# A change to a kernel

A Trainium2 kernel in Tile for eight cores. Each change is traced through the code before it is run; then its result is given, and at the end why.

## The inputs

From the reference program:

~~~python
kernel_name = 'mk_conv_seq_d2_conv_nhwc256_95fdbd'
~~~

The reference program's inputs, by name, type and shape, before any split over the cores:

~~~text
x: bfloat16 [4, 64, 256, 256]
L0_conv_z: bfloat16 [1, 256, 33]
L0_conv_Xw1: bfloat16 [33, 64]
L0_conv_Xb1: bfloat16 [64]
L0_conv_Xw2: bfloat16 [64, 64]
L0_conv_Xb2: bfloat16 [64]
L0_conv_Xw3: bfloat16 [64, 64]
L0_conv_Xb3: bfloat16 [64]
L0_conv_Xwo: bfloat16 [64, 64]
L0_conv_Xfreq: bfloat16 [1, 64]
L0_conv_Yw1: bfloat16 [33, 64]
L0_conv_Yb1: bfloat16 [64]
L0_conv_Yw2: bfloat16 [64, 64]
L0_conv_Yb2: bfloat16 [64]
L0_conv_Yw3: bfloat16 [64, 64]
L0_conv_Yb3: bfloat16 [64]
L0_conv_Ywo: bfloat16 [64, 64]
L0_conv_Yfreq: bfloat16 [1, 64]
L0_conv_bias: bfloat16 [64]
~~~

## The kernel

This version passes the check below.

~~~python
import math
import numpy as np
import ml_dtypes
import concourse.bass as bass
from concourse import mybir
from concourse.libnrt import PhysicalAddress, get_dma_mask_from_physical, logical_to_physical_core_id
BF = mybir.dt.bfloat16
F32 = mybir.dt.float32
ALU = mybir.AluOpType
ACT = mybir.ActivationFunctionType
POOL = mybir.EngineType.Pool
B, C, H, W = 4, 64, 256, 256
NCH = 8
NSAMP = -(-B * H * W // 9)
OFF = [4 * b % 9 for b in range(B)]
PW = 1160
IX = 136
MAGIC = 12582912.0
ROWS = 4096
def input_shard_spec():
    ax = ("core_a", "core_b", "hbm")
    return {
        "x": (None, ax, None, None),
        "L0_conv_Xwo": (None, ax),
        "L0_conv_Ywo": (None, ax),
        "L0_conv_bias": (ax,),
    }
def _decay_table():
    t = np.linspace(0.0, 1.0, 256).astype(np.float32)
    deltas = np.linspace(math.log(0.01) / 1.5, math.log(0.01) / 0.3, 64).astype(np.float32)
    d = np.exp(-t[None, :] * np.abs(deltas)[:, None]).astype(np.float32)
    tab = np.zeros((8, 16, 256), np.float32)
    for r in range(8):
        tab[r, 0:8] = d[8 * r:8 * r + 8] / 512.0
        tab[r, 8:16] = d[8 * r:8 * r + 8]
    return tab.reshape(128, 256)
def rev(ap, start, n):
    return bass.AP(ap.tensor, ap.offset + start, [list(ap.ap[0]), [-1, n]])
def kernel(tc, ins, outs):
    nc = tc.nc
    out = outs[0]
    x = ins["x"]
    L = lambda n: ins["L0_conv_" + n]
    dec_d = nc.inline_tensor(_decay_table(), name="decay_tab")
    idb_d = nc.inline_tensor(np.eye(128, dtype=np.float32).astype(ml_dtypes.bfloat16), name="ident_b")
    idf_np = np.zeros((64, 3, 64), np.float32)
    idf_np[:, 0] = np.eye(64)
    idf_np[:, 1] = 1.5 * np.eye(64)
    idf_np[:, 2] = 0.01 * np.eye(64)
    idf_d = nc.inline_tensor(idf_np.reshape(64, 192), name="ident_f")
    yd = [nc.dram_tensor(f"yd{b}", [NCH, H * W], BF) for b in range(B)]
    pid = nc.sync.partition_id()
    keep = tc.sbuf_pool(name="keep", bufs=1)
    keepp = keep.__enter__()
    X = [keepp.tile([128, ROWS], BF, name=f"X{b}") for b in range(B)]
    O = X
    BD = keepp.tile([128, 128], BF, name="BD")
    nb = keepp.tile([128, 1], F32, name="nb")
    psA = tc.psum_pool(name="psA", bufs=2)
    psa = psA.__enter__()
    convc = tc.sbuf_pool(name="conv", bufs=1)
    cp = convc.__enter__()
    xs = [cp.tile([128, NCH, 2, 256], BF, name=f"xs{b}") for b in range(B)]
    A = [cp.tile([128, 2, PW], BF, name=f"A{c}") for c in range(NCH)]
    TX = [cp.tile([128, 256], BF, name=f"TX{c}") for c in range(NCH)]
    TY = [cp.tile([128, 392], BF, name=f"TY{c}") for c in range(NCH)]
    XS = cp.tile([128, 9, NCH, 29], BF, name="XS")
    Cs = cp.tile([128, 8, NCH, 36], BF, name="Cs")
    Z = cp.tile([128, 9, NCH, 36], BF, name="Z")
    idx = cp.tile([128, 432], BF, name="idx")
    idb = idx[:, IX:IX + 128]
    DB = cp.tile([128, NCH, 128], BF, name="DB")
    idf = cp.tile([64, 3, 64], F32, name="idf")
    z_sb = cp.tile([128, 2, 33], BF, name="z_sb")
    zT = cp.tile([33, 256], BF, name="zT")
    W1 = cp.tile([33, 128], BF, name="W1")
    W23b = cp.tile([128, 2, 64], BF, name="W23b")
    WOb = cp.tile([128, 8], BF, name="WOb")
    W2 = cp.tile([128, 128], F32, name="W2")
    W3 = cp.tile([128, 128], F32, name="W3")
    WO = cp.tile([128, 16], F32, name="WO")
    brow = cp.tile([1, 3, 128], BF, name="brow")
    ones1 = cp.tile([1, 128], BF, name="ones1")
    fqb = cp.tile([128, 1], BF, name="fqb")
    fq = cp.tile([128, 1], F32, name="fq")
    biasb = cp.tile([1, 8], BF, name="biasb")
    biasc = cp.tile([128, 8], F32, name="biasc")
    dec = cp.tile([16, 256], F32, name="dec")
    hrev = cp.tile([16, 512], BF, name="hrev")
    G = cp.tile([64, 65], F32, name="G")
    Gall = cp.tile([64, 8, 65], F32, name="Gall")
    ones64 = cp.tile([64, 128], F32, name="ones64")
    sy, sc, gp = nc.sync, nc.scalar, nc.gpsimd
    zd = L("z") if len(L("z").shape) == 2 else L("z")[0]
    sy.dma_start(out=z_sb[:], in_=zd.rearrange("(a p) e -> p a e", p=128))
    sc.dma_start(out=idb, in_=idb_d[:, :])
    sy.dma_start(out=W1[:, 0:64], in_=L("Xw1")[:, :])
    sc.dma_start(out=W1[:, 64:128], in_=L("Yw1")[:, :])
    for l in range(3):
        for k, n in enumerate("XY"):
            gp.dma_start(out=brow[0:1, l, 64 * k:64 * k + 64], in_=L(f"{n}b{l + 1}")[None, :])
    sy.dma_start(out=fqb[0:64, :], in_=L("Xfreq").rearrange("a f -> f a"))
    sc.dma_start(out=fqb[64:128, :], in_=L("Yfreq").rearrange("a f -> f a"))
    def load_x(b, h):
        sy.dma_start(out=xs[b][:, 4 * h:4 * h + 4], in_=x[b, 4 * h:4 * h + 4].rearrange("c (k p) w -> p (c k) w", p=128))
    sc.dma_start(out=W23b[0:64, 0, :], in_=L("Xw2")[:, :])
    sc.dma_start(out=W23b[64:128, 0, :], in_=L("Yw2")[:, :])
    load_x(0, 0)
    sc.dma_start(out=W23b[0:64, 1, :], in_=L("Xw3")[:, :])
    sc.dma_start(out=W23b[64:128, 1, :], in_=L("Yw3")[:, :])
    load_x(1, 0)
    sc.dma_start(out=WOb[0:64, :], in_=L("Xwo")[:, :])
    sc.dma_start(out=WOb[64:128, :], in_=L("Ywo")[:, :])
    gp.dma_start(out=biasb[:], in_=L("bias")[None, :])
    sy.dma_start(out=dec[:], in_=dec_d[bass.ds(pid * 16, 16), :])
    load_x(2, 0)
    load_x(3, 0)
    nc.vector.memset(ones1[:], 1.0)
    nc.vector.memset(W2[:], 0.0)
    nc.vector.memset(W3[:], 0.0)
    nc.vector.memset(WO[:], 0.0)
    gp.memset(hrev[:, 256:512], 0.0)
    gp.memset(idx[:, 0:IX], 0.0)
    gp.memset(idx[:, IX + 128:432], 0.0)
    gp.memset(Z[:, 8, :, :], 1.0)
    gp.memset(Cs[:, 7, :, :], 0.0)
    for c in range(NCH):
        gp.memset(TY[c][:, 0:8], 0.0)
        gp.memset(TY[c][:, 264:392], 0.0)
        for k in range(2):
            a = A[c][:, k, :]
            gp.memset(bass.AP(a.tensor, a.offset + 256, [list(a.ap[0]), [288, 4], [1, 40]]), 0.0)
    gp.memset(ones64[:], 1.0)
    with tc.sbuf_pool(name="mlp", bufs=2) as mp:
        pz = psa.tile([33, 256], BF, name="pz", tag="m")
        for a in range(2):
            nc.tensor.transpose(pz[:, 128 * a:128 * a + 128], z_sb[:, a, :], idb)
        nc.vector.tensor_copy(zT[:], pz[:])
        nc.vector.tensor_scalar(fq[:], fqb[:], 1.0 / (2.0 * math.pi), None, ALU.mult)
        def widen(l):
            for k in range(2):
                p = slice(64 * k, 64 * k + 64)
                if l < 2:
                    nc.vector.tensor_copy((W2, W3)[l][p, p], W23b[p, l, :])
                else:
                    nc.vector.tensor_copy(WO[p, 8 * k:8 * k + 8], WOb[p, :])
        hprev = [zT[:, 0:128], zT[:, 128:256]]
        for l, Wl in enumerate((W1, W2, W3)):
            pms = []
            for f in range(2):
                pm = psa.tile([128, 128], F32, name="pm", tag="m")
                nc.tensor.matmul(pm[:], brow[0:1, l, :], ones1[:], start=True, stop=False)
                nc.tensor.matmul(pm[:], Wl[:], hprev[f], start=False, stop=True)
                pms.append(pm)
            hn = []
            for f in range(2):
                pm = pms[f]
                t = mp.tile([128, 128], F32, name="t", tag=f"t{f}")
                u = mp.tile([128, 128], F32, name="u", tag=f"u{f}")
                nf = mp.tile([128, 128], F32, name="nf", tag=f"nf{f}")
                h = mp.tile([128, 128], F32, name="h", tag=f"h{f}")
                nc.vector.tensor_scalar(t[:], pm[:], fq[:], MAGIC, ALU.mult, ALU.add)
                nc.scalar.activation(u[:], pm[:], ACT.Identity, scale=fq[:])
                nc.vector.scalar_tensor_tensor(nf[:], t[:], MAGIC, u[:], ALU.subtract, ALU.subtract)
                nc.scalar.activation(h[:], nf[:], ACT.Sin, scale=-6.283185)
                hn.append(h[:])
            hprev = hn
            widen(l)
        po = psa.tile([16, 256], F32, name="po", tag="m")
        for f in range(2):
            nc.tensor.matmul(po[:, 128 * f:128 * f + 128], WO[:], hprev[f], start=True, stop=True)
        nc.vector.tensor_tensor(rev(hrev[:, :], 255, 256), po[:], dec[:], ALU.mult)
    def strip_src(row):
        s = hrev[row:row + 1, :]
        return bass.AP(s.tensor, s.offset, [list(s.ap[0]), [1, 128], [1, 256]])
    def strip_x(c):
        sy.dma_start(out=TX[c][:], in_=strip_src(c))
    def strip_y(c):
        sy.dma_start(out=TY[c][:, 8:264], in_=strip_src(8 + c))
    strip_x(0)
    strip_x(1)
    strip_y(0)
    for c in range(2, NCH):
        strip_x(c)
        strip_y(c - 1)
        if c < 6:
            load_x(c - 2, 1)
    strip_y(NCH - 1)
    sy.dma_start(out=idf[:], in_=idf_d[:, :].rearrange("p (a s) -> p a s", a=3))
    pb = psa.tile([128, 8], F32, name="pb", tag="m")
    nc.tensor.matmul(pb[:], ones1[:], biasb[:], start=True, stop=True)
    nc.vector.tensor_copy(biasc[:], pb[:])
    for c in range(1, NCH, 2):
        gp.tensor_scalar(DB[:, c, :], idb, biasc[:, c:c + 1], None, ALU.mult)
    def sampled_x(h):
        for t in range(3):
            px = psa.tile([128, 3, 4, 29], F32, name="px", tag="c")
            for u in range(3):
                s = 3 * t + u
                for hc in range(2):
                    for b in range(B):
                        j = IX + (2 * s) % 9 - OFF[b] - 128 * hc
                        xv = xs[b][:, 4 * h, hc, :]
                        src = bass.AP(xv.tensor, xv.offset + s, [list(xv.ap[0]), [512, 4], [9, 29 if s < 4 else 28]])
                        o = px[32 * b:32 * b + 32, u, :, 0:29 if s < 4 else 28]
                        nc.tensor.matmul(o, idx[:, j:j + 280:9], src, start=(hc == 0), stop=(hc == 1))
            bb = biasc[:, 4 * h:4 * h + 4]
            for s0, s1, n in ((3 * t, min(3 * t + 3, 4), 29), (max(3 * t, 4), 3 * t + 3, 28)):
                if s1 <= s0:
                    continue
                bv = bass.AP(bb.tensor, bb.offset, [list(bb.ap[0]), [0, s1 - s0], [1, 4], [0, n]])
                nc.vector.tensor_tensor(XS[:, s0:s1, 4 * h:4 * h + 4, 0:n], px[:, s0 - 3 * t:s1 - 3 * t, :, 0:n], bv, ALU.mult)
    gp.memset(XS[:, 4:9, :, 28], 0.0)
    def stage1(c, b):
        p1 = psa.tile([128, 2, 256], F32, name="p1", tag=("s1", "s2")[b % 2])
        for wc in range(2):
            nc.tensor.matmul(p1[:, wc, :], xs[b][:, c, 0, 128 * wc:128 * wc + 128], rev(TX[c][:, :], 255, 256), start=True, stop=False)
            nc.tensor.matmul(p1[:, wc, 128:256], xs[b][:, c, 1, 128 * wc:128 * wc + 128], rev(TX[c][:, :], 255, 128), start=False, stop=True)
        o = 288 * b + OFF[b]
        if b == 3:
            nc.vector.tensor_copy(A[c][:, :, o:o + 256], p1[:])
        else:
            nc.scalar.copy(A[c][:, :, o:o + 256], p1[:])
    def sampled(c):
        pc = psa.tile([128, 9, 29], F32, name="pc", tag="c")
        ty = TY[c][:, :]
        for s in range(9):
            r = (2 * s) % 9
            for wc in range(2):
                i0 = 14 * wc
                src = bass.AP(ty.tensor, ty.offset + 8 + 255 + 128 * wc - s - 9 * i0, [list(ty.ap[0]), [-9, 29 - i0]])
                nc.tensor.matmul(pc[:, s, i0:29], A[c][:, wc, r:r + 9 * 127 + 1:9], src, start=(wc == 0), stop=(wc == 1))
        dst = Cs[:, 0:7, c, :].rearrange("p d (s i) -> p d s i", i=4)
        a = pc[:, :, 0:28].rearrange("p s (d i) -> p d s i", i=4)
        v = XS[:, :, c, 0:28].rearrange("p s (d i) -> p d s i", i=4)
        nc.vector.tensor_tensor(dst, a, v, ALU.add)
        nc.vector.tensor_tensor(Cs[:, 7, c, 0:33:4], pc[:, :, 28], XS[:, :, c, 28], ALU.add)
    sampled_x(0)
    for c in range(NCH):
        for b in range(B):
            stage1(c, b)
        if c == 3:
            sampled_x(1)
        if c > 0:
            sampled(c - 1)
    sampled(NCH - 1)
    def bulk1(b, c):
        p2 = psa.tile([128, 2, 256], F32, name="p2", tag=("s1", "s2")[c % 2])
        o = 288 * b + OFF[b]
        for e in range(2):
            nc.tensor.matmul(p2[:, e, :], A[c][:, 0, o + 128 * e:o + 128 * e + 128], rev(TY[c][:, :], 8 + 255, 256), start=True, stop=False)
            if c % 2:
                nc.tensor.matmul(p2[:, e, :], DB[:, c, :], xs[b][:, c, e], start=False, stop=False)
            nc.tensor.matmul(p2[:, e, 128:256], A[c][:, 1, o + 128 * e:o + 128 * e + 128], rev(TY[c][:, :], 8 + 255, 128), start=False, stop=True)
        y = yp.tile([128, 2, 256], BF, name="y", tag="y")
        if c % 2:
            nc.scalar.copy(y[:], p2[:])
        else:
            nc.vector.scalar_tensor_tensor(y[:], xs[b][:, c], biasc[:, c:c + 1], p2[:], ALU.mult, ALU.add)
        sy.dma_start(out=yd[b][c].rearrange("(e p w) -> p e w", e=2, w=256), in_=y[:])
    def bulk(b, c0=0, c1=NCH):
        for c in range(c0, c1):
            bulk1(b, c)
    yp_c = tc.sbuf_pool(name="yp", bufs=8)
    yp = yp_c.__enter__()
    np_c = tc.sbuf_pool(name="nsp", bufs=2)
    npl = np_c.__enter__()
    with tc.collective(replica_groups=[list(range(8))], shared_outs=[Z[:], Gall[:]] + [t[:] for t in X], sems=6) as cc:
        inc = cc.remote_dma_broadcast_einops(Z[:, 0:8], Cs[:], remote_sem=cc.sems[0], rearrange="R p S c j -> S p R c j")
        cc.wait_inc(cc.sems[0], inc, acquire=[Z[:]])
        def send_bulk(b):
            i = cc.remote_dma_broadcast_einops(X[b][:], yd[b][:, :], remote_sem=cc.sems[2 + b], rearrange="R c (S q f) -> S (q R c) f", sizes={"q": 2, "f": ROWS})
            cc.wait_inc(cc.sems[2 + b], i, acquire=[X[b][:]])
        bulk(0)
        pg = psa.tile([64, 72], F32, name="pg", tag="c")
        for j in range(36):
            nc.tensor.matmul(pg[:], Z[:, 0:8, :, j].rearrange("p r c -> p (r c)"), Z[:, 0:9, :, j].rearrange("p r c -> p (r c)"), start=(j == 0), stop=(j == 35))
        nc.scalar.copy(G[:], pg[:, 0:65])
        inc = cc.remote_dma_broadcast_einops(Gall[:], G[:], remote_sem=cc.sems[1], repeat="R p f -> S p R f")
        cc.wait_inc(cc.sems[1], inc, acquire=[Gall[:]])
        send_bulk(0)
        bulk(1)
        send_bulk(1)
        bulk(2)
        send_bulk(2)
        with tc.high_priority():
            gs = npl.tile([64, 65], F32, name="gs", tag="gs")
            nc.vector.tensor_reduce(gs[:], Gall[:].rearrange("p r f -> p f r"), mybir.AxisListType.X, ALU.add)
            cov = npl.tile([64, 64], F32, name="cov", tag="cov")
            nc.vector.scalar_tensor_tensor(cov[:], gs[:, 0:64], 1.0 / NSAMP, idf[:, 2, :], ALU.mult, ALU.add)
            mean = npl.tile([64, 1], F32, name="mean", tag="mean")
            nc.vector.tensor_scalar(mean[:], gs[:, 64:65], 1.0 / NSAMP, None, ALU.mult)
            sq = npl.tile([64, 64], F32, name="sq", tag="sq")
            rss = npl.tile([64, 1], F32, name="rss", tag="rss")
            nc.vector.scalar_tensor_tensor(sq[:], cov[:], 1.0, cov[:], ALU.mult, ALU.mult, accum_out=rss[:])
            pn = psa.tile([128, 1], F32, name="pn", tag="m")
            nc.tensor.matmul(pn[:], ones64[:], rss[:], start=True, stop=True)
            nrm = npl.tile([128, 2], F32, name="nrm", tag="nrm")
            inv = npl.tile([128, 2], F32, name="inv", tag="inv")
            nc.scalar.activation(nrm[:, 0:1], pn[:], ACT.Sqrt)
            nc.vector.reciprocal(inv[:, 0:1], nrm[:, 0:1])
            nc.scalar.activation(nrm[:, 1:2], nrm[:, 0:1], ACT.Sqrt)
            nc.vector.reciprocal(inv[:, 1:2], nrm[:, 1:2])
            Wt = npl.tile([64, 128], F32, name="Wt", tag="Wt")
            nc.vector.tensor_scalar(Wt[:, 0:64], cov[:], inv[0:64, 0:1], -0.5, ALU.mult, ALU.mult)
            Wn = npl.tile([64, 128], F32, name="Wn", tag="Wt")
            nc.vector.tensor_tensor(Wn[:, 64:128], Wt[:, 0:64], idf[:, 1, :], ALU.add)
            pw = psa.tile([64, 64], F32, name="pw0", tag="m")
            nc.tensor.matmul(pw[:], Wn[:, 64:128], Wt[:, 0:64], start=True, stop=True)
            nc.scalar.copy(Wn[:, 0:64], pw[:])
            Wt = Wn
            for it in range(1, 5):
                pT = psa.tile([64, 64], F32, name="pT", tag="m")
                nc.tensor.matmul(pT[:], idf[:, 1, :], idf[:, 0, :], start=True, stop=False)
                nc.tensor.matmul(pT[:], Wt[:, 64:128], Wt[:, 0:64], start=False, stop=True)
                T = npl.tile([64, 2, 64], F32, name="T", tag="T")
                if it < 4:
                    nc.scalar.copy(T[:, 0, :], pT[:])
                    pw = psa.tile([64, 128], F32, name="pw", tag="m")
                    nc.tensor.matmul(pw[:], T[:, 0, :], Wt[:], start=True, stop=True)
                    Wt = npl.tile([64, 128], F32, name="Wt2", tag="Wt")
                    nc.scalar.copy(Wt[:], pw[:])
                else:
                    nc.scalar.copy(T[:, 0, :], pT[:])
                    nc.vector.tensor_copy(T[:, 1, :], pT[:])
                    pw = psa.tile([128, 64], F32, name="pD", tag="m")
                    nc.tensor.matmul(pw[:], T[:].rearrange("p a f -> p (a f)"), Wt[:, 64:128], start=True, stop=True)
            Df = npl.tile([64, 2, 64], F32, name="Df", tag="Df")
            nc.vector.memset(BD[:], 0.0)
            nc.vector.tensor_scalar(BD[0:64, 0:64], pw[0:64, :], inv[0:64, 1:2], None, ALU.mult)
            nc.scalar.mul(BD[64:128, 64:128], pw[64:128, :], inv[64:128, 1:2])
            for a in range(2):
                nc.vector.tensor_scalar(Df[:, a, :], pw[0:64, :], inv[0:64, 1:2], None, ALU.mult)
            pnb = psa.tile([128, 1], F32, name="pnb", tag="m")
            nc.tensor.matmul(pnb[:], Df[:].rearrange("p a f -> p (a f)"), mean[:], start=True, stop=True)
            nc.scalar.mul(nb[:], pnb[:], -1.0)
        bulk(3)
        send_bulk(3)
    np_c.__exit__(None, None, None)
    yp_c.__exit__(None, None, None)
    convc.__exit__(None, None, None)
    def apply(b):
        for k in range(8):
            pa = psa.tile([128, 512], F32, name="pa", tag=("s1", "s2")[k % 2])
            nc.tensor.matmul(pa[:], BD[:], X[b][:, 512 * k:512 * k + 512], start=True, stop=True)
            o = O[b][:, 512 * k:512 * k + 512]
            if k % 2 == 0:
                nc.scalar.activation(o, pa[:], ACT.Identity, bias=nb[:])
            else:
                nc.vector.tensor_scalar(o, pa[:], nb[:], None, ALU.add)
    ov = out.rearrange("b c h w -> b c (h w)")
    def store(r, b, tile):
        for q in range(2):
            o = (32 * r + 16 * q) * W
            sy.dma_start(out=ov[b, :, o:o + ROWS], in_=tile[64 * q:64 * q + 64, :])
    for b in range(B):
        apply(b)
        with tc.If(pid == 0):
            store(0, b, O[b])
    with tc.sbuf_pool(name="slots", bufs=1) as slp:
        slot = [[slp.tile([128, ROWS], BF, name=f"sl{k}_{b}") for b in range(B)] for k in range(5)]
        slot += [[nc.dram_tensor(f"sd{k}_{b}", [128, ROWS], BF) for b in range(B)] for k in range(2)]
        def gather(pairs):
            outs_ = [slot[k][b][:] for _, k in pairs for b in range(B)]
            with tc.collective(replica_groups=[list(range(8))], shared_outs=outs_, sems=len(outs_)) as g:
                for arm in tc.SwitchCoreId([POOL], n=256):
                    base = arm.logical - arm.logical % 8
                    rank = arm.logical % 8
                    phys = [logical_to_physical_core_id(base + r, arm.node_id_4, trn_type="TRN2") for r in range(8)]
                    dpa = PhysicalAddress.from_phys(phys[0])
                    mask = [get_dma_mask_from_physical(phys[r], phys[0]) for r in range(8)]
                    mine = [k for r, k in pairs if r == rank]
                    for n_, (r, k) in enumerate(pairs):
                        if r != rank:
                            continue
                        for b in range(B):
                            g.remote_dma(slot[k][b][:], O[b][:], remote_sem=g.sems[n_ * B + b], pid=dpa.pnc, routing_id=dpa.rid, dma_engine_mask=mask[r])
                    if not mine:
                        g.wait_entry_barrier(synchronizes=[nb[:]])
                    if rank == 0:
                        for n_, (r, k) in enumerate(pairs):
                            for b in range(B):
                                g.wait_inc(g.sems[n_ * B + b], bin(mask[r]).count("1"), acquire=[slot[k][b][:]])
            with tc.If(pid == 0):
                for b in range(B):
                    for r, k in pairs:
                        store(r, b, slot[k][b])
        gather([(1, 0), (2, 1), (3, 2), (4, 3), (5, 4), (6, 5), (7, 6)])
    psA.__exit__(None, None, None)
    keep.__exit__(None, None, None)
~~~

## The check

Each version is built for the chip and then run in the instruction-level simulator with its race detector on. The run must end, and the outputs must be finite and agree with the reference within bounds. A version can fail by a data race, a semaphore race, a deadlock, NaN or inf, wrong values, a read of memory that it has not written, or a refusal by the build. The simulator fills memory that was never written with NaN and refuses most reads of bytes that still belong to an earlier tile. Tile gives a tile its slot at its first write; tiles of one tag take their slots in the order in which the code first writes them, while other ready work may be reordered; a deadlock over slots is found when the kernel is built.

## Change 1, to the kernel above

~~~diff
--- before.py
+++ after.py
@@ -63,8 +63,8 @@
     xs = [cp.tile([128, NCH, 2, 256], BF, name=f"xs{b}") for b in range(B)]
     A = [cp.tile([128, 2, PW], BF, name=f"A{c}") for c in range(NCH)]
     TX = [cp.tile([128, 256], BF, name=f"TX{c}") for c in range(NCH)]
-    TY = [cp.tile([128, 392], BF, name=f"TY{c}") for c in range(NCH)]
-    XS = cp.tile([128, 9, NCH, 29], BF, name="XS")
+    TY = [cp.tile([128, 424], BF, name=f"TY{c}") for c in range(NCH)]
+    XS = cp.tile([128, 9, NCH, 32], BF, name="XS")
     Cs = cp.tile([128, 8, NCH, 36], BF, name="Cs")
     Z = cp.tile([128, 9, NCH, 36], BF, name="Z")
     idx = cp.tile([128, 432], BF, name="idx")
@@ -90,6 +90,8 @@
     G = cp.tile([64, 65], F32, name="G")
     Gall = cp.tile([64, 8, 65], F32, name="Gall")
     ones64 = cp.tile([64, 128], F32, name="ones64")
+    sched = tc.manual_schedule()
+    sched.__enter__()
     sy, sc, gp = nc.sync, nc.scalar, nc.gpsimd
     zd = L("z") if len(L("z").shape) == 2 else L("z")[0]
     sy.dma_start(out=z_sb[:], in_=zd.rearrange("(a p) e -> p a e", p=128))
@@ -116,21 +118,25 @@
     load_x(2, 0)
     load_x(3, 0)
     nc.vector.memset(ones1[:], 1.0)
+    warm = cp.tile([1, 8], F32, name="warm")
+    nc.scalar.activation(warm[:], ones1[0:1, 0:8], ACT.Sin)
     nc.vector.memset(W2[:], 0.0)
     nc.vector.memset(W3[:], 0.0)
     nc.vector.memset(WO[:], 0.0)
-    gp.memset(hrev[:, 256:512], 0.0)
     gp.memset(idx[:, 0:IX], 0.0)
     gp.memset(idx[:, IX + 128:432], 0.0)
-    gp.memset(Z[:, 8, :, :], 1.0)
-    gp.memset(Cs[:, 7, :, :], 0.0)
+    gp.memset(hrev[:, 256:512], 0.0)
+    gp.memset(XS[:, :, :, 29:32], 0.0)
+    gp.memset(XS[:, 4:9, :, 0], 0.0)
     for c in range(NCH):
         gp.memset(TY[c][:, 0:8], 0.0)
-        gp.memset(TY[c][:, 264:392], 0.0)
+        gp.memset(TY[c][:, 264:424], 0.0)
         for k in range(2):
             a = A[c][:, k, :]
             gp.memset(bass.AP(a.tensor, a.offset + 256, [list(a.ap[0]), [288, 4], [1, 40]]), 0.0)
+    gp.memset(Z[:, 8, :, :], 1.0)
     gp.memset(ones64[:], 1.0)
+    gp.memset(BD[:], 0.0)
     with tc.sbuf_pool(name="mlp", bufs=2) as mp:
         pz = psa.tile([33, 256], BF, name="pz", tag="m")
         for a in range(2):
@@ -152,15 +158,14 @@
                 nc.tensor.matmul(pm[:], brow[0:1, l, :], ones1[:], start=True, stop=False)
                 nc.tensor.matmul(pm[:], Wl[:], hprev[f], start=False, stop=True)
                 pms.append(pm)
-            hn = []
+            hn, ts, us, nfs = [], [], [], []
             for f in range(2):
-                pm = pms[f]
                 t = mp.tile([128, 128], F32, name="t", tag=f"t{f}")
                 u = mp.tile([128, 128], F32, name="u", tag=f"u{f}")
+                nc.vector.tensor_scalar(t[:], pms[f][:], fq[:], MAGIC, ALU.mult, ALU.add)
+                nc.scalar.activation(u[:], pms[f][:], ACT.Identity, scale=fq[:])
                 nf = mp.tile([128, 128], F32, name="nf", tag=f"nf{f}")
                 h = mp.tile([128, 128], F32, name="h", tag=f"h{f}")
-                nc.vector.tensor_scalar(t[:], pm[:], fq[:], MAGIC, ALU.mult, ALU.add)
-                nc.scalar.activation(u[:], pm[:], ACT.Identity, scale=fq[:])
                 nc.vector.scalar_tensor_tensor(nf[:], t[:], MAGIC, u[:], ALU.subtract, ALU.subtract)
                 nc.scalar.activation(h[:], nf[:], ACT.Sin, scale=-6.283185)
                 hn.append(h[:])
@@ -173,68 +178,72 @@
     def strip_src(row):
         s = hrev[row:row + 1, :]
         return bass.AP(s.tensor, s.offset, [list(s.ap[0]), [1, 128], [1, 256]])
-    def strip_x(c):
+    def strips(c):
         sy.dma_start(out=TX[c][:], in_=strip_src(c))
-    def strip_y(c):
-        sy.dma_start(out=TY[c][:, 8:264], in_=strip_src(8 + c))
-    strip_x(0)
-    strip_x(1)
-    strip_y(0)
-    for c in range(2, NCH):
-        strip_x(c)
-        strip_y(c - 1)
-        if c < 6:
-            load_x(c - 2, 1)
-    strip_y(NCH - 1)
+        gp.dma_start(out=TY[c][:, 8:264], in_=strip_src(8 + c))
+    load_x(0, 1)
+    strips(0)
+    strips(1)
+    for c in range(2, 5):
+        load_x(c - 1, 1)
+        strips(c)
+    for c in range(5, NCH):
+        strips(c)
     sy.dma_start(out=idf[:], in_=idf_d[:, :].rearrange("p (a s) -> p a s", a=3))
     pb = psa.tile([128, 8], F32, name="pb", tag="m")
     nc.tensor.matmul(pb[:], ones1[:], biasb[:], start=True, stop=True)
     nc.vector.tensor_copy(biasc[:], pb[:])
-    for c in range(1, NCH, 2):
+    for c in range(NCH):
         gp.tensor_scalar(DB[:, c, :], idb, biasc[:, c:c + 1], None, ALU.mult)
     def sampled_x(h):
         for t in range(3):
-            px = psa.tile([128, 3, 4, 29], F32, name="px", tag="c")
+            px = psa.tile([128, 3, 4, 32], F32, name="px", tag="c")
             for u in range(3):
                 s = 3 * t + u
+                i0 = 0 if s < 4 else 1
                 for hc in range(2):
                     for b in range(B):
                         j = IX + (2 * s) % 9 - OFF[b] - 128 * hc
                         xv = xs[b][:, 4 * h, hc, :]
-                        src = bass.AP(xv.tensor, xv.offset + s, [list(xv.ap[0]), [512, 4], [9, 29 if s < 4 else 28]])
-                        o = px[32 * b:32 * b + 32, u, :, 0:29 if s < 4 else 28]
-                        nc.tensor.matmul(o, idx[:, j:j + 280:9], src, start=(hc == 0), stop=(hc == 1))
+                        src = bass.AP(xv.tensor, xv.offset + s + 252 - 9 * i0, [list(xv.ap[0]), [512, 4], [-9, 29 - i0]])
+                        nc.tensor.matmul(px[32 * b:32 * b + 32, u, :, i0:29], idx[:, j:j + 280:9], src, start=(hc == 0), stop=(hc == 1))
             bb = biasc[:, 4 * h:4 * h + 4]
-            for s0, s1, n in ((3 * t, min(3 * t + 3, 4), 29), (max(3 * t, 4), 3 * t + 3, 28)):
+            for s0, s1, i0 in ((3 * t, min(3 * t + 3, 4), 0), (max(3 * t, 4), 3 * t + 3, 1)):
                 if s1 <= s0:
                     continue
-                bv = bass.AP(bb.tensor, bb.offset, [list(bb.ap[0]), [0, s1 - s0], [1, 4], [0, n]])
-                nc.vector.tensor_tensor(XS[:, s0:s1, 4 * h:4 * h + 4, 0:n], px[:, s0 - 3 * t:s1 - 3 * t, :, 0:n], bv, ALU.mult)
-    gp.memset(XS[:, 4:9, :, 28], 0.0)
+                bv = bass.AP(bb.tensor, bb.offset, [list(bb.ap[0]), [0, s1 - s0], [1, 4], [0, 29 - i0]])
+                nc.vector.tensor_tensor(XS[:, s0:s1, 4 * h:4 * h + 4, i0:29], px[:, s0 - 3 * t:s1 - 3 * t, :, i0:29], bv, ALU.mult)
     def stage1(c, b):
         p1 = psa.tile([128, 2, 256], F32, name="p1", tag=("s1", "s2")[b % 2])
         for wc in range(2):
             nc.tensor.matmul(p1[:, wc, :], xs[b][:, c, 0, 128 * wc:128 * wc + 128], rev(TX[c][:, :], 255, 256), start=True, stop=False)
             nc.tensor.matmul(p1[:, wc, 128:256], xs[b][:, c, 1, 128 * wc:128 * wc + 128], rev(TX[c][:, :], 255, 128), start=False, stop=True)
         o = 288 * b + OFF[b]
-        if b == 3:
+        if b % 2:
             nc.vector.tensor_copy(A[c][:, :, o:o + 256], p1[:])
         else:
             nc.scalar.copy(A[c][:, :, o:o + 256], p1[:])
     def sampled(c):
-        pc = psa.tile([128, 9, 29], F32, name="pc", tag="c")
-        ty = TY[c][:, :]
-        for s in range(9):
-            r = (2 * s) % 9
-            for wc in range(2):
-                i0 = 14 * wc
-                src = bass.AP(ty.tensor, ty.offset + 8 + 255 + 128 * wc - s - 9 * i0, [list(ty.ap[0]), [-9, 29 - i0]])
-                nc.tensor.matmul(pc[:, s, i0:29], A[c][:, wc, r:r + 9 * 127 + 1:9], src, start=(wc == 0), stop=(wc == 1))
-        dst = Cs[:, 0:7, c, :].rearrange("p d (s i) -> p d s i", i=4)
-        a = pc[:, :, 0:28].rearrange("p s (d i) -> p d s i", i=4)
-        v = XS[:, :, c, 0:28].rearrange("p s (d i) -> p d s i", i=4)
-        nc.vector.tensor_tensor(dst, a, v, ALU.add)
-        nc.vector.tensor_tensor(Cs[:, 7, c, 0:33:4], pc[:, :, 28], XS[:, :, c, 28], ALU.add)
+        pc = psa.tile([128, 8, 36], F32, name="pc", tag="c")
+        for t in range(3):
+            n = (16, 4)[t == 2]
+            for k in range(3):
+                for g in range(4):
+                    s, m0 = (8, 32 * g) if t == 2 else (4 * t + g, 0)
+                    r = (2 * s) % 9
+                    if k < 2:
+                        j = 8 + 3 - s + 128 * k
+                        lhs = TY[c][:, j:j + 280:9]
+                        av = A[c][:, k, :]
+                        src = bass.AP(av.tensor, av.offset + r + 9 * m0, [list(av.ap[0]), [9 * n, 8], [9, n]])
+                    else:
+                        lhs = XS[:, s, c, :]
+                        src = idx[:, IX + m0:IX + m0 + 8 * n].rearrange("p (d j) -> p d j", d=8)
+                    nc.tensor.matmul(pc[32 * g:32 * g + 32, :, 16 * t:16 * t + n], lhs, src, start=(k == 0), stop=(k == 2))
+        if c % 2:
+            nc.vector.tensor_copy(Cs[:, :, c, :], pc[:])
+        else:
+            nc.scalar.copy(Cs[:, :, c, :], pc[:])
     sampled_x(0)
     for c in range(NCH):
         for b in range(B):
@@ -244,23 +253,36 @@
         if c > 0:
             sampled(c - 1)
     sampled(NCH - 1)
-    def bulk1(b, c):
-        p2 = psa.tile([128, 2, 256], F32, name="p2", tag=("s1", "s2")[c % 2])
-        o = 288 * b + OFF[b]
-        for e in range(2):
-            nc.tensor.matmul(p2[:, e, :], A[c][:, 0, o + 128 * e:o + 128 * e + 128], rev(TY[c][:, :], 8 + 255, 256), start=True, stop=False)
-            if c % 2:
-                nc.tensor.matmul(p2[:, e, :], DB[:, c, :], xs[b][:, c, e], start=False, stop=False)
-            nc.tensor.matmul(p2[:, e, 128:256], A[c][:, 1, o + 128 * e:o + 128 * e + 128], rev(TY[c][:, :], 8 + 255, 128), start=False, stop=True)
-        y = yp.tile([128, 2, 256], BF, name="y", tag="y")
-        if c % 2:
-            nc.scalar.copy(y[:], p2[:])
-        else:
-            nc.vector.scalar_tensor_tensor(y[:], xs[b][:, c], biasc[:, c:c + 1], p2[:], ALU.mult, ALU.add)
-        sy.dma_start(out=yd[b][c].rearrange("(e p w) -> p e w", e=2, w=256), in_=y[:])
-    def bulk(b, c0=0, c1=NCH):
-        for c in range(c0, c1):
-            bulk1(b, c)
+    nc.scalar.activation(warm[:], ones1[0:1, 0:8], ACT.Sqrt)
+    images = iter([(b, c) for b in range(B) for c in range(NCH)])
+    done = [0] * B
+    def bulk(n=1, act=None):
+        for _ in range(n):
+            b, c = next(images)
+            on_act = (c % 2 == 1) if act is None else act
+            p2 = psa.tile([128, 2, 256], F32, name="p2", tag=("s1", "s2")[c % 2])
+            o = 288 * b + OFF[b]
+            for e in range(2):
+                nc.tensor.matmul(p2[:, e, :], A[c][:, 0, o + 128 * e:o + 128 * e + 128], rev(TY[c][:, :], 8 + 255, 256), start=True, stop=False)
+                if on_act:
+                    nc.tensor.matmul(p2[:, e, :], DB[:, c, :], xs[b][:, c, e], start=False, stop=False)
+                nc.tensor.matmul(p2[:, e, 128:256], A[c][:, 1, o + 128 * e:o + 128 * e + 128], rev(TY[c][:, :], 8 + 255, 128), start=False, stop=True)
+            y = yp.tile([128, 2, 256], BF, name="y", tag="y")
+            if on_act:
+                nc.scalar.copy(y[:], p2[:])
+            else:
+                nc.vector.scalar_tensor_tensor(y[:], xs[b][:, c], biasc[:, c:c + 1], p2[:], ALU.mult, ALU.add)
+            (sy if b < 2 else gp).dma_start(out=yd[b][c].rearrange("(e p w) -> p e w", e=2, w=256), in_=y[:])
+            done[b] += 1
+    def apply(b):
+        for k in range(8):
+            pa = psa.tile([128, 512], F32, name="pa", tag=("s1", "s2")[k % 2])
+            nc.tensor.matmul(pa[:], BD[:], X[b][:, 512 * k:512 * k + 512], start=True, stop=True)
+            o = O[b][:, 512 * k:512 * k + 512]
+            if k % 2 == 0:
+                nc.scalar.activation(o, pa[:], ACT.Identity, bias=nb[:])
+            else:
+                nc.vector.tensor_scalar(o, pa[:], nb[:], None, ALU.add)
     yp_c = tc.sbuf_pool(name="yp", bufs=8)
     yp = yp_c.__enter__()
     np_c = tc.sbuf_pool(name="nsp", bufs=2)
@@ -271,92 +293,92 @@
         def send_bulk(b):
             i = cc.remote_dma_broadcast_einops(X[b][:], yd[b][:, :], remote_sem=cc.sems[2 + b], rearrange="R c (S q f) -> S (q R c) f", sizes={"q": 2, "f": ROWS})
             cc.wait_inc(cc.sems[2 + b], i, acquire=[X[b][:]])
-        bulk(0)
+        bulk(7)
         pg = psa.tile([64, 72], F32, name="pg", tag="c")
         for j in range(36):
             nc.tensor.matmul(pg[:], Z[:, 0:8, :, j].rearrange("p r c -> p (r c)"), Z[:, 0:9, :, j].rearrange("p r c -> p (r c)"), start=(j == 0), stop=(j == 35))
         nc.scalar.copy(G[:], pg[:, 0:65])
         inc = cc.remote_dma_broadcast_einops(Gall[:], G[:], remote_sem=cc.sems[1], repeat="R p f -> S p R f")
         cc.wait_inc(cc.sems[1], inc, acquire=[Gall[:]])
+        bulk(5)
         send_bulk(0)
-        bulk(1)
-        send_bulk(1)
-        bulk(2)
-        send_bulk(2)
-        with tc.high_priority():
-            gs = npl.tile([64, 65], F32, name="gs", tag="gs")
-            nc.vector.tensor_reduce(gs[:], Gall[:].rearrange("p r f -> p f r"), mybir.AxisListType.X, ALU.add)
-            cov = npl.tile([64, 64], F32, name="cov", tag="cov")
-            nc.vector.scalar_tensor_tensor(cov[:], gs[:, 0:64], 1.0 / NSAMP, idf[:, 2, :], ALU.mult, ALU.add)
-            mean = npl.tile([64, 1], F32, name="mean", tag="mean")
-            nc.vector.tensor_scalar(mean[:], gs[:, 64:65], 1.0 / NSAMP, None, ALU.mult)
-            sq = npl.tile([64, 64], F32, name="sq", tag="sq")
-            rss = npl.tile([64, 1], F32, name="rss", tag="rss")
-            nc.vector.scalar_tensor_tensor(sq[:], cov[:], 1.0, cov[:], ALU.mult, ALU.mult, accum_out=rss[:])
-            pn = psa.tile([128, 1], F32, name="pn", tag="m")
-            nc.tensor.matmul(pn[:], ones64[:], rss[:], start=True, stop=True)
-            nrm = npl.tile([128, 2], F32, name="nrm", tag="nrm")
-            inv = npl.tile([128, 2], F32, name="inv", tag="inv")
-            nc.scalar.activation(nrm[:, 0:1], pn[:], ACT.Sqrt)
-            nc.vector.reciprocal(inv[:, 0:1], nrm[:, 0:1])
-            nc.scalar.activation(nrm[:, 1:2], nrm[:, 0:1], ACT.Sqrt)
-            nc.vector.reciprocal(inv[:, 1:2], nrm[:, 1:2])
-            Wt = npl.tile([64, 128], F32, name="Wt", tag="Wt")
-            nc.vector.tensor_scalar(Wt[:, 0:64], cov[:], inv[0:64, 0:1], -0.5, ALU.mult, ALU.mult)
-            Wn = npl.tile([64, 128], F32, name="Wn", tag="Wt")
-            nc.vector.tensor_tensor(Wn[:, 64:128], Wt[:, 0:64], idf[:, 1, :], ALU.add)
-            pw = psa.tile([64, 64], F32, name="pw0", tag="m")
-            nc.tensor.matmul(pw[:], Wn[:, 64:128], Wt[:, 0:64], start=True, stop=True)
-            nc.scalar.copy(Wn[:, 0:64], pw[:])
-            Wt = Wn
-            for it in range(1, 5):
-                pT = psa.tile([64, 64], F32, name="pT", tag="m")
-                nc.tensor.matmul(pT[:], idf[:, 1, :], idf[:, 0, :], start=True, stop=False)
-                nc.tensor.matmul(pT[:], Wt[:, 64:128], Wt[:, 0:64], start=False, stop=True)
-                T = npl.tile([64, 2, 64], F32, name="T", tag="T")
-                if it < 4:
-                    nc.scalar.copy(T[:, 0, :], pT[:])
-                    pw = psa.tile([64, 128], F32, name="pw", tag="m")
-                    nc.tensor.matmul(pw[:], T[:, 0, :], Wt[:], start=True, stop=True)
-                    Wt = npl.tile([64, 128], F32, name="Wt2", tag="Wt")
-                    nc.scalar.copy(Wt[:], pw[:])
-                else:
-                    nc.scalar.copy(T[:, 0, :], pT[:])
-                    nc.vector.tensor_copy(T[:, 1, :], pT[:])
-                    pw = psa.tile([128, 64], F32, name="pD", tag="m")
-                    nc.tensor.matmul(pw[:], T[:].rearrange("p a f -> p (a f)"), Wt[:, 64:128], start=True, stop=True)
-            Df = npl.tile([64, 2, 64], F32, name="Df", tag="Df")
-            nc.vector.memset(BD[:], 0.0)
-            nc.vector.tensor_scalar(BD[0:64, 0:64], pw[0:64, :], inv[0:64, 1:2], None, ALU.mult)
-            nc.scalar.mul(BD[64:128, 64:128], pw[64:128, :], inv[64:128, 1:2])
-            for a in range(2):
-                nc.vector.tensor_scalar(Df[:, a, :], pw[0:64, :], inv[0:64, 1:2], None, ALU.mult)
-            pnb = psa.tile([128, 1], F32, name="pnb", tag="m")
-            nc.tensor.matmul(pnb[:], Df[:].rearrange("p a f -> p (a f)"), mean[:], start=True, stop=True)
-            nc.scalar.mul(nb[:], pnb[:], -1.0)
-        bulk(3)
-        send_bulk(3)
+        gs = npl.tile([64, 65], F32, name="gs", tag="gs")
+        nc.vector.tensor_reduce(gs[:], Gall[:].rearrange("p r f -> p f r"), mybir.AxisListType.X, ALU.add)
+        cov = npl.tile([64, 64], F32, name="cov", tag="cov")
+        nc.vector.scalar_tensor_tensor(cov[:], gs[:, 0:64], 1.0 / NSAMP, idf[:, 2, :], ALU.mult, ALU.add)
+        sq = npl.tile([64, 64], F32, name="sq", tag="sq")
+        rss = npl.tile([64, 1], F32, name="rss", tag="rss")
+        nc.vector.scalar_tensor_tensor(sq[:], cov[:], 1.0, cov[:], ALU.mult, ALU.mult, accum_out=rss[:])
+        pn = psa.tile([128, 1], F32, name="pn", tag="m")
+        nc.tensor.matmul(pn[:], ones64[:], rss[:], start=True, stop=True)
+        bulk(1, act=False)
+        nrm = npl.tile([128, 2], F32, name="nrm", tag="nrm")
+        inv = npl.tile([128, 2], F32, name="inv", tag="inv")
+        nc.scalar.activation(nrm[:, 0:1], pn[:], ACT.Sqrt)
+        nc.vector.reciprocal(inv[:, 0:1], nrm[:, 0:1])
+        Wt = npl.tile([64, 128], F32, name="Wt", tag="Wt")
+        nc.vector.tensor_scalar(Wt[:, 0:64], cov[:], inv[0:64, 0:1], -0.5, ALU.mult, ALU.mult)
+        Wn = npl.tile([64, 128], F32, name="Wn", tag="Wt")
+        nc.vector.tensor_tensor(Wn[:, 64:128], Wt[:, 0:64], idf[:, 1, :], ALU.add)
+        pw = psa.tile([64, 64], F32, name="pw0", tag="m")
+        nc.tensor.matmul(pw[:], Wn[:, 64:128], Wt[:, 0:64], start=True, stop=True)
+        nc.scalar.copy(Wn[:, 0:64], pw[:])
+        mean = npl.tile([64, 1], F32, name="mean", tag="mean")
+        nc.vector.tensor_scalar(mean[:], gs[:, 64:65], 1.0 / NSAMP, None, ALU.mult)
+        bulk(1, act=False)
+        Wt = Wn
+        for it in range(1, 5):
+            pT = psa.tile([64, 64], F32, name="pT", tag="m")
+            nc.tensor.matmul(pT[:], idf[:, 1, :], idf[:, 0, :], start=True, stop=False)
+            nc.tensor.matmul(pT[:], Wt[:, 64:128], Wt[:, 0:64], start=False, stop=True)
+            T = npl.tile([64, 2, 64], F32, name="T", tag="T")
+            nc.scalar.copy(T[:, 0, :], pT[:])
+            if it < 4:
+                bulk(1, act=False)
+                pw = psa.tile([64, 128], F32, name="pw", tag="m")
+                nc.tensor.matmul(pw[:], T[:, 0, :], Wt[:], start=True, stop=True)
+                Wt = npl.tile([64, 128], F32, name="Wt2", tag="Wt")
+                nc.scalar.copy(Wt[:], pw[:])
+                if it == 1:
+                    nc.scalar.activation(nrm[:, 1:2], nrm[:, 0:1], ACT.Sqrt)
+                    nc.vector.reciprocal(inv[:, 1:2], nrm[:, 1:2])
+                if done[1] == 8 and done[2] == 0:
+                    send_bulk(1)
+                bulk(1, act=False)
+            else:
+                nc.vector.tensor_copy(T[:, 1, :], pT[:])
+                pw = psa.tile([128, 64], F32, name="pD", tag="m")
+                nc.tensor.matmul(pw[:], T[:].rearrange("p a f -> p (a f)"), Wt[:, 64:128], start=True, stop=True)
+        Df = npl.tile([64, 2, 64], F32, name="Df", tag="Df")
+        nc.vector.tensor_scalar(BD[0:64, 0:64], pw[0:64, :], inv[0:64, 1:2], None, ALU.mult)
+        nc.scalar.mul(BD[64:128, 64:128], pw[64:128, :], inv[64:128, 1:2])
+        nc.vector.tensor_scalar(Df[:, 0, :], pw[0:64, :], inv[0:64, 1:2], None, ALU.mult)
+        nc.scalar.mul(Df[:, 1, :], pw[0:64, :], inv[0:64, 1:2])
+        pnb = psa.tile([128, 1], F32, name="pnb", tag="m")
+        nc.tensor.matmul(pnb[:], Df[:].rearrange("p a f -> p (a f)"), mean[:], start=True, stop=True)
+        nc.scalar.mul(nb[:], pnb[:], -1.0)
+        apply(0)
+        for b in range(B):
+            if done[b] < 8:
+                bulk(8 - done[b])
+                send_bulk(b)
+        apply(1)
     np_c.__exit__(None, None, None)
     yp_c.__exit__(None, None, None)
     convc.__exit__(None, None, None)
-    def apply(b):
-        for k in range(8):
-            pa = psa.tile([128, 512], F32, name="pa", tag=("s1", "s2")[k % 2])
-            nc.tensor.matmul(pa[:], BD[:], X[b][:, 512 * k:512 * k + 512], start=True, stop=True)
-            o = O[b][:, 512 * k:512 * k + 512]
-            if k % 2 == 0:
-                nc.scalar.activation(o, pa[:], ACT.Identity, bias=nb[:])
-            else:
-                nc.vector.tensor_scalar(o, pa[:], nb[:], None, ALU.add)
     ov = out.rearrange("b c h w -> b c (h w)")
     def store(r, b, tile):
         for q in range(2):
             o = (32 * r + 16 * q) * W
             sy.dma_start(out=ov[b, :, o:o + ROWS], in_=tile[64 * q:64 * q + 64, :])
-    for b in range(B):
-        apply(b)
-        with tc.If(pid == 0):
-            store(0, b, O[b])
+    apply(2)
+    apply(3)
+    with tc.If(pid == 0):
+        for b in range(B):
+            for h in range(2):
+                dst = ov[b, :, 0:2 * ROWS].rearrange("c (q f) -> q c f", q=2)[:, :, 2048 * h:2048 * h + 2048]
+                sy.dma_start(out=dst, in_=O[b][:, 2048 * h:2048 * h + 2048])
+    sched.__exit__(None, None, None)
     with tc.sbuf_pool(name="slots", bufs=1) as slp:
         slot = [[slp.tile([128, ROWS], BF, name=f"sl{k}_{b}") for b in range(B)] for k in range(5)]
         slot += [[nc.dram_tensor(f"sd{k}_{b}", [128, ROWS], BF) for b in range(B)] for k in range(2)]
~~~

### Trace

1. Hunks in order.
   - TY grows from 392 to 424 columns, and XS from 29 to 32.
   - `tc.manual_schedule()` opens after the tiles.
   - `warm` is added. Some memsets move, and XS pad memsets and a BD memset on `gp` appear. The Cs memset goes.
   - The MLP loop is reshuffled.
   - TY strips move to the `gp` queue, and the second-half x loads are re-spaced. DB is built for all c.
   - `sampled_x` writes reversed columns into px `[128, 3, 4, 32]`.
   - `stage1` splits its copies by parity of b.
   - `sampled` transposes its product into pc `[128, 8, 36]` and adds XS by a third matmul.
   - `bulk` becomes an iterator with counters `done`. `apply` moves up.
   - Sends, the Newton chain and applies are interleaved. Stores for rank 0 are merged.

2. Sizes. TY grows 64 bytes per tile, 512 bytes over eight. XS grows 9·8·3·2 = 432 bytes. `warm` is 32 bytes of data. Growth is small. px is 3·4·32·4 = 1536 bytes and pc is 8·36·4 = 1152 bytes, each inside one 2 KiB bank. Tags m, c, s1, s2 with two buffers each still make eight banks.

3. Start-up. `warm` reads `ones1[0:1, 0:8]`, written by the vector memset one line above, and Sin of 1.0 is finite. hrev's upper half is cleared before the strips read it. In the MLP, t and u are both written before nf reads them, and h after nf. The unused lists `ts`, `us`, `nfs` touch nothing. `gp.memset(BD[:], 0.0)` targets SBUF, legal for GpSimd, and the two diagonal blocks are written later.

4. x loads: `load_x(0, 1)`, then c = 2, 3, 4 gives b = 1, 2, 3. All four second halves arrive. Strips 0, 1, 2–4, 5–7 cover eight channels. The `gp` copies are plain SBUF-to-SBUF DMAs with the former source and destination patterns.

5. Does `sampled` read past TY? `j = 8 + 3 - s + 128 * k` is smallest at s = 8, k = 0: 3. It is largest at s = 0, k = 1: 139, whose 32nd column is 139 + 279 = 418, below 424. Columns 0:8, 8:264 and 264:424 are all written.

6. Does it read past A? With n = 16 the last element is r + 9·16·7 + 9·15 = r + 1143, at most 1151 of 1160. With t = 2 the last is 7 + 864 + 252 + 27 = 1150. The gap memsets cover 256–296, 544–584, 832–872 and 1120–1160, and the data 0–256, 292–548, 584–840 and 867–1123, so no hole remains.

7. Are the values the same set? Old column 8+255+128k−s−9i' with i' = 28−i is 11−s+128k+9i, the new column. XS uses s+252−9i, the same reversal. For i = 29..31, k = 0 starts at 272−s ≥ 264, all zero, and k = 1 lies above that; XS pads are zero by `XS[:, :, :, 29:32]`. At i = 0, s ≥ 4, the k = 0 column is 11−s ≤ 7, zero, and XS is zeroed there, while k = 1 uses column 139−s. That is the same column the old code used at i' = 28, so the term is unchanged. The order of samples does not alter the Gram sum.

8. PSUM bits in pc. For each t, k = 0 starts each of four quadrants once, then k = 1 and k = 2 add, and only then does the next t start on other columns. The Trainium skill's PSUM page says a start clears bits for a bank and the quadrants written, not data, so finished columns survive. Columns 0:16, 16:32, 32:36 on all four quadrants fill pc before the copy. Cs[:, :, c, :] is therefore complete and its lost memset is not needed. px likewise closes both hc passes per u before the next start in the quadrant.

9. The iterator. `images` yields (0,0)…(0,7), (1,0)…(3,7), 32 in all. Is every image counted and sent? Running it:
   - `bulk(7)`: done = [7, 0, 0, 0].
   - `bulk(5)`: done = [8, 4, 0, 0]; then `send_bulk(0)`. Image 0 is complete at its send.
   - after `pn`: `bulk(1, act=False)`: done[1] = 5.
   - after `mean`: done[1] = 6.

10. Newton loop, it = 1: the first `bulk(1, act=False)` gives done[1] = 7. The test `if done[1] == 8 and done[2] == 0:` sees 7 and 0: false. The second `bulk` gives done[1] = 8.

11. it = 2: the first `bulk` takes (2, 0), so done[2] = 1 before the test. The test sees 8 and 1: false. The second makes done[2] = 2. it = 3: done[2] = 3, the test is false, then 4. it = 4 has no bulk. The test is false on all three trips; done[1] = 8 with done[2] = 0 holds only between the end of trip 1 and the first bulk of trip 2, where no test stands.

12. Can a later line send image 1? The closing loop is `for b in range(B): if done[b] < 8: bulk(8 - done[b]); send_bulk(b)`. With done = [8, 8, 4, 0], b = 0 and 1 are skipped. b = 2 takes 4 and sends; b = 3 takes 8 and sends. The iterator is used up exactly at 32. `send_bulk(1)` is never traced.

13. Who else writes X[1]? The removed code had an unconditional `send_bulk(1)`; with it go the remote broadcast into X[1] and the wait on `cc.sems[3]`. X[1] comes from `keepp.tile` with no memset, and O is X, written only by `apply`. Listing X in `shared_outs` declares a destination but carries no data.

14. `apply(1)` then runs `nc.tensor.matmul(pa[:], BD[:], X[b][:, 512 * k:512 * k + 512], ...)` at b = 1, k = 0. Those 512 columns have no writer on any core. No wait hangs, since the wait for `cc.sems[3]` was never emitted either. The read meets never-written bytes, which the simulator fills with NaN. How the builder treats a shared output that is never sent is not in the printed lines.

15. Remaining places. `apply(0)` follows `send_bulk(0)` with its acquire of X[0], and BD and nb precede it. inv[:, 1:2] is written at it = 1, before its use after the loop. Df has one half written on each engine, both before pnb. The merged store maps `c (q f) -> q c f` with 2·64 rows to O's partition 64q + c, matching the old two-part store.

16. Weighing: the sampling rewrite holds up. The missing send of image 1 is certain on every schedule, and its first consequence is the read of X[1] in `apply(1)`. NaN in output image 1 would be the later face of the same fault. The forecast is a read of memory that was never written.

Verdict before the run: it reads memory that it has not written, or goes out of bounds (chance of passing: 3 in 100).

### Result

The version read memory that it had not written, or went out of bounds.

~~~text
concourse.bass_interp.WorkerFailure: Worker process crashed during simulation: 1 (exit code 1), 2 (exit code 1), 3 (exit code 1), 4 (exit code 1), 5 (exit code 1), 6 (exit code 1), 7 (exit code 1), 8 (exit code 1)
Worker 1 raised RuntimeError: Attempt to read data for sbuf tensor X1_100 (id: 7) accessed memory that's uninitialized
(The other workers' errors are in this exception's `raised`, and on stderr.)
~~~

## Trying a fix

Steps 10 to 14 found this fault: `X1_100` in the message is the tile `X[1]`, read uninitialized by `apply(1)` because the guarded `send_bulk(1)` is never traced. The test must stand after the second `bulk` of each trip, where trip 1 holds `done` = [8, 8, 0, 0].

~~~diff
--- before.py
+++ after.py
@@ -343,7 +343,7 @@
                     nc.scalar.activation(nrm[:, 1:2], nrm[:, 0:1], ACT.Sqrt)
                     nc.vector.reciprocal(inv[:, 1:2], nrm[:, 1:2])
+                bulk(1, act=False)
                 if done[1] == 8 and done[2] == 0:
                     send_bulk(1)
-                bulk(1, act=False)
             else:
                 nc.vector.tensor_copy(T[:, 1, :], pT[:])
~~~

The test now sees 8 and 0 on trip 1 and sends image 1 once; trips 2 and 3 see `done[2]` at 2 and 4. All eight `yd[1]` stores precede the send, and `apply(1)` waits for its count through `acquire`. No memory is added and all 32 images are still taken. The remaining risk is a fault in the later applies, merged store or gather that the early stop hid. Chance of passing: 89 in 100.

The patched version passed the check.

The run confirms that sending image 1 on trip 1 closes the fault and that the later applies, store and gather pass behind it; the patched version was not run on a chip. The patch cures the fault and gives up only the placing of that send ahead of one `bulk` call. "The test must stand after the second `bulk`" is too strong: the closing loop, before `apply(1)`, could also send image 1.

## Why change 1 failed

The rule that decides the case is that a plain matmul's read of unwritten memory fails. It comes from the check and the message; the missing writer comes from the code. Before the change the send of image 1 was unconditional and stood right after `bulk(1)`, so no counter could skip it.

A chip (not run) would be harmed: the code transfers no bulk data into `X[1]`, so the output for image 1 would be built from leftover SBUF bytes.

The trace in hindsight. The forecast was right, and so was its cause. Steps 9 to 12 decided it, and their counters recount correctly. One slip: step 3 says `ones1` is written "one line above"; the memset is two lines above, with the `warm` tile line between, and the order holds. The bounds recount: 418 below 424, and 1151 and 1150 below 1160. Step 14 left open how the builder treats a shared output that is never sent; the result settles it, since the simulation was reached. The patched version keeps the sampling rewrite.

To carry over. When a change replaces unconditional sends by sends guarded by counters that advance while the kernel is traced, tabulate the counters at each test, the fallback loop included, and confirm that every buffer is sent before it is read.
